# Decoder block: grouped-query attention, then a gated feed-forward with LoRA

A Trainium2 kernel in raw Bass, and a series of changes to it. Each change is traced through the code, then its result is given.

The kernel runs a normalised token stream through 64 attention slots, one per pair of key-value head and batch row, and then through 24 up-projection steps with a rank-2 LoRA term and the down projection. Most fp32 matmul operands are held as a high and a low part, and `three` adds three matmuls to make one product. In a slot the tensor engine writes scores, the vector engine masks them and takes the maximum, the scalar engine exponentiates, and gpsimd scales by the reciprocal; the tensor engine then transposes into PSUM bank 4, the scalar and vector engines split that into `pT_h` and `pT_l`, and the products go through banks 5 and 6 into `xres`. Slots run as 2 leading ones, a body of 16 taken 3 times, and a tail that also starts the feed-forward. All order between the engines comes from hand-written semaphore counts, with `at` turning a slot's count into a per-turn value.

## The inputs

The reference program's inputs, by name, type and shape:

~~~text
x: float32 [8, 128, 512]
ctx_4096: float32 [8, 128, 512]
mask_BxSxS2_ff0: float32 [8, 128, 128]
L0_attn_w1: float32 [512, 512]
L0_attn_w2: float32 [512, 512]
L0_attn_b2: float32 [512]
L0_attn_sparse_mask: float32 [512, 512]
L0_xattn_wq: float32 [512, 4096]
L0_xattn_wk: float32 [512, 1024]
L0_xattn_wv: float32 [512, 1024]
L0_xattn_wo: float32 [4096, 512]
L0_ffn_w1q: float32 [1376, 128]
L0_ffn_a1: float32 [2, 512]
L0_ffn_b1: float32 [1376, 2]
L0_ffn_w3q: float32 [1376, 128]
L0_ffn_a3: float32 [2, 512]
L0_ffn_b3: float32 [1376, 2]
L0_ffn_w2q: float32 [512, 344]
L0_ffn_a2: float32 [2, 1376]
L0_ffn_b2: float32 [512, 2]
~~~

## The kernel

This version passes the check below. Parts that the changes do not touch are left out, as marked.

~~~python
from contextlib import ExitStack
import numpy as np
import concourse.bass as bass
from concourse import mybir
F32 = mybir.dt.float32
F32R = mybir.dt.float32r
ALU = mybir.AluOpType
ACT = mybir.ActivationFunctionType
AX = mybir.AxisListType
P = 128
B, S, D = 8, 128, 512
KC = D // P
TOK = B * S
HALF = TOK // 2
QH, KV, DK = 32, 8, 128
HG = QH // KV
FF = 1376
FQ = FF // 4
FT = (FQ + P - 1) // P
EPS = 1e-5
RANK = 2
LORA_SCALE = 0.5
STK = 96
LOWEST = -3.4e38
SLOTS = KV * B
TE = HG + 1
CH_A, CH_CTX = 8, 8
CH0 = CH_A + CH_CTX
CH_PAIR, CH_EVEN = 20, 11
NCH = CH0 + KV // 2 * CH_PAIR
WK, WQ = 0, 1
WV = WQ + HG
RING = 4
LAG = 3
FIRST, BODY = 2, 16
TURNS = 3
SPLIT_AT = [[[0], [1], [2], [3], [4, 5], [6, 7], [8], [9, 10]],
            [[0], [1], [2], [3], [4], [5], [6], [7, 8]]]
def first_chunk(g):
    return CH0 + CH_PAIR * (g // 2) + CH_EVEN * (g % 2)
# ... lines 41 to 48 left out
def tiles_of(n):
    if n == -1:
        return list(range(TE)) + [TE, TE + 1]
    half = {3: (n + 5) // 4, 0: (n + 4) // 4, 1: (n + 3) // 4, 2: (n + 2) // 4}[n % 4]
    if half >= 2 * KV:
        return []
    return [TE * half + e for e in {3: [0, 1], 0: [2], 1: [3], 2: [4]}[n % 4]]
def chunks_of(n):
    if n >= SLOTS - B:
        return []
    g = n // B + 1
    return [first_chunk(g) + i for i in SPLIT_AT[g % 2][n % B]]
def decoder_block(nc, stream, x, mask, consts, spmask, b2, w1q, w3q, w2q, a_cols, bg_rows, bu_rows,
                  a2_cols, b2_rows, out):
    with ExitStack() as ctx:
        def sem(name):
            return ctx.enter_context(nc.semaphore(name))
        def sb(scope, name, shape, dt=F32):
            return scope.enter_context(nc.sbuf_tensor(name, shape, dt))
        ps = ctx.enter_context(nc.psum_tensor("ps", [P, 8, 512], F32))
# ... lines 69 to 213 left out
        down, outd, stored = sem("down"), sem("outd"), [sem(f"stored{i}") for i in range(4)]
        def three(pe, dst, a_hi, a_lo, b_hi, b_lo, first, last):
            pe.matmul(dst, a_hi, b_hi, start=first, stop=False)
            pe.matmul(dst, a_hi, b_lo, start=False, stop=False)
            return pe.matmul(dst, a_lo, b_hi, start=False, stop=last)
        def f(ap):
            return ap.bitcast(F32)
        def at(value, per_turn, turn):
            return value if turn is None else turn * per_turn + value
# ... lines 223 to 237 left out
        def chunk_src(c):
            src = stg[:, c % RING, :]
            if c >= CH0 and place_of(c)[1][0] == "v":
                return src.rearrange("p (k c) -> p k c", k=KC)
            return src
        def values_of(n):
            b = n % B
            return (vo_h[:, b, :], vo_l[:, b, :]) if n // B % 2 else (ve_h[:, b % 2, :], ve_l[:, b % 2, :])
        def makes_values(n):
            return n < SLOTS and n // B % 2 == 0
        def value_count(n):
            return B * (n // (2 * B)) + (n % B + 1 if n // B % 2 == 0 else B)
        turns_a = [(1, 0), (1, 1)]
        for b in range(B + LAG):
            turns_a += [(1, b + 2)] * (b + 2 < B) + [(2, b - LAG)] * (b >= LAG)
        place_a = {t: i for i, t in enumerate(turns_a)}
        early_tiles = {B - 1: [0], B: [1, 2], B + 1: [3, 4], B + 2: [5, 6]}
        PRE = 4
        def early_chunks(b):
            rest = CH0 + CH_EVEN - CH_A - PRE
            return range(CH_A + PRE + rest * b // (B + LAG), CH_A + PRE + rest * (b + 1) // (B + LAG))
        UPS = FT * 4
        TAIL = SLOTS - B + 2
        LATE = TAIL + 2
        t3_bank = [7, 2, 7, 2, 7, 7, 7, 7]
        down_bank = [4, 5, 7, 4, 5, 7, 4, 0]
        def up_of(i):
            t = i % UPS // 4
            return i // UPS, t, i % 4, min(P, FQ - t * P)
        loop_slots = range(FIRST, FIRST + BODY)
        tail_slots = range(FIRST + BODY * TURNS, SLOTS + 2)
        TPT, CPT, VPT = TE * BODY // 4, CH_PAIR, B
        block = ctx.enter_context(nc.Block())
        @block.sync
        def _(sp):
            def load_chunk(c, turn=None, src=None):
                if c >= RING:
                    if c - RING < CH_A:
                        sp.wait_ge(wlo, c - RING + 1)
# ... lines 277 to 300 left out
            sp.wait_ge(tile_mm, TE * 2 * KV)
            sp.wait_ge(vmm, SLOTS // 2)
            sp.wait_ge(chunk_lo, NCH - CH_A)
            sp.dma_start(a_raw[:], a_cols.rearrange("(k p) c -> p k c", p=P)).then_inc(in_ff[0], 16)
            sp.dma_start(g1_raw[:], w1q).then_inc(in_ff[0], 16)
            sp.dma_start(g3_raw[:], w3q).then_inc(in_ff[0], 16)
            sp.dma_start(bg_raw[:], bg_rows).then_inc(in_ff[1], 16)
            sp.dma_start(bu_raw[:], bu_rows).then_inc(in_ff[1], 16)
            sp.dma_start(a2c[:], a2_cols).then_inc(in_ff[3], 16)
            sp.wait_ge(womm, SLOTS - B)
            sp.dma_start(g2_raw[:, 0:FT - 1, :], w2q[0:(FT - 1) * P].rearrange("(t p) n -> p t n", p=P))\
              .then_inc(in_ff[2], 16)
            sp.dma_start(g2_raw[0:FQ - (FT - 1) * P, FT - 1, :], w2q[(FT - 1) * P:FQ]).then_inc(in_ff[2], 16)
            sp.dma_start(bd_raw[:], b2_rows).then_inc(in_ff[2], 16)
            for b in range(B):
                sp.wait_ge(outd, b + 1)
# ... lines 317 to 320 left out
        def _(pe):
# ... lines 322 to 391 left out
            def slot(n, turn=None):
                b, g = n % B, n // B
                if n < SLOTS:
                    pe.wait_ge(q_lo, at(n + 1, BODY, turn))
                    if n >= 2:
                        pe.wait_ge(masked, at(n - 1, BODY, turn))
                    for h in range(HG):
                        mm = three(pe, ps[:, n % 2, h * P:(h + 1) * P],
                                   qs_h[:, 1 + h, :], qs_l[:, 1 + h, :],
                                   qs_h[:, 0, :], qs_l[:, 0, :], True, True)
                    mm.then_inc(scored, 1)
                for t in tiles_of(n):
                    project(t, turn)
                if 1 <= n <= SLOTS:
                    pe.wait_ge(normd, at(n, BODY, turn))
                    if n >= 2:
                        pe.wait_ge(pT_lod, at(n - 1, BODY, turn))
                    for h in range(HG):
                        mm = pe.transpose(ps[:, 4, h * P:(h + 1) * P], pr[:, (n - 1) % 2, h, :], ident)
                    mm.then_inc(pT, 1)
                if TAIL + 2 <= n <= SLOTS:
                    transpose_c(n - TAIL - 2)
                if n >= 2:
                    m = n - 2
                    pe.wait_ge(o_lod, at(m + 1, BODY, turn))
                    pe.wait_ge(chunk_lo, at(first_chunk(m // B + 1) - CH_A, CPT, turn))
                    if m >= 1:
                        pe.wait_ge(accd, at(m, BODY, turn))
                    for h in range(HG):
                        cols = slice(h * P, (h + 1) * P)
                        mm = three(pe, ps[:, 6, :], o_h[:, cols], o_l[:, cols],
                                   wo_h[:, (m // B) % 2, h, :], wo_l[:, (m // B) % 2, h, :],
                                   h == 0, h == HG - 1)
                    mm.then_inc(womm, 1)
                if makes_values(n):
                    pe.wait_ge(chunk_lo, at(first_chunk(g) + WV + 2 - CH_A, CPT, turn))
                    if n >= 1:
                        pe.wait_ge(v_lod, at(value_count(n) - 1, VPT, turn))
                    cols = slice(b * S, (b + 1) * S)
                    for k in range(KC):
                        mm = three(pe, ps[:, 7, 0:2 * P], cT_h[:, k, cols], cT_l[:, k, cols],
                                   wv_h[:, k].rearrange("p g c -> p (g c)"),
                                   wv_l[:, k].rearrange("p g c -> p (g c)"), k == 0, k == KC - 1)
                    mm.then_inc(vmm, 1)
                if 1 <= n <= SLOTS:
                    m = n - 1
                    pe.wait_ge(pT_lod, at(m + 1, BODY, turn))
                    pe.wait_ge(v_lod, at(value_count(m), VPT, turn))
                    if m >= 1:
                        pe.wait_ge(o_lod, at(m, BODY, turn))
                    three(pe, ps[:, 5, :], *values_of(m), pT_h[:], pT_l[:], True, True).then_inc(pv, 1)
            def lora_in(hf):
                pe.wait_ge(a_lo, 1)
                pe.wait_ge(t3_lo, 4 * hf + 4)
                for k in range(KC):
                    mm = three(pe, ps[0:STK, 3 + hf, :], a_h[:, k, :], a_l[:, k, :],
                               xc_h[:, k, :], xc_l[:, k, :], k == 0, k == KC - 1)
                mm.then_inc(umm, 1)
            def up(i):
                hf, t, j, rows = up_of(i)
                cols = slice(j * FQ + t * P, j * FQ + t * P + rows)
                toks = slice(hf * HALF, (hf + 1) * HALF)
                if i == 0:
                    pe.wait_ge(g_lo, 4)
                if i % UPS == 0:
                    pe.wait_ge(xs_lod, hf + 1)
                if i >= 2:
                    pe.wait_ge(gated, i - 1)
                halves = ((0, g1_h, g1_l, bg_s, bg_lod), (1, g3_h, g3_l, bu_s, bu_lod))
                for s, w_h, w_l, _, _ in halves:
                    three(pe, ps[0:rows, 2 * s + i % 2, :], w_h[:, cols], w_l[:, cols], xs_h[:, toks],
                          xs_l[:, toks], True, False)
                if i % UPS == 0:
                    pe.wait_ge(u_lod, hf + 1)
                for s, _, _, rows_s, parts in halves:
                    if i == 0:
                        pe.wait_ge(parts, 1)
                    mm = pe.matmul(ps[0:rows, 2 * s + i % 2, :], rows_s[:, cols], u_s[:, toks],
                                   start=False, stop=True)
                mm.then_inc(gu, 1)
            def lora_out(hf):
                pe.wait_ge(seld, 1)
                pe.wait_ge(l_lod, hf + 1)
                if hf == 1:
                    pe.wait_ge(v3_lo, 1)
                for r in range(RANK):
                    pe.matmul(ps[0:STK, 6, :], sel[:, r, :], lo_h[:, r, :], start=(r == 0), stop=False)
                    mm = pe.matmul(ps[0:STK, 6, :], sel[:, r, :], lo_l[:, r, :], start=False,
                                   stop=(r == RANK - 1))
                mm.then_inc(vm, 1)
            def down_rows(b, t):
                if t == 0:
                    if b == 0:
                        pe.wait_ge(g2_lo, 1)
                    if 3 <= b < B - 1:
                        pe.wait_ge(outd, b - 2)
                    if b == B - 1:
                        pe.wait_ge(gated, 2 * UPS - 1)
                pe.wait_ge(gs_lod, FT * (b // 4) + t + 1)
                rows = min(P, FQ - t * P)
                cols = slice((b % 4) * S, (b % 4 + 1) * S)
                three(pe, ps[:, down_bank[b], :], gs_h[0:rows, t, cols], gs_l[0:rows, t, cols],
                      g2_h[0:rows, t, :], g2_l[0:rows, t, :], t == 0, False)
            def down_lora(b):
                pe.wait_ge(bd_lo, 1)
                pe.wait_ge(v3_lo, b // 4 + 1)
                cols = slice((b % 4) * S, (b % 4 + 1) * S)
# ... lines 499 to 513 left out
                up(i)
                if i == 3:
                    transpose_c(B - 2)
                if i == 5:
                    transpose_c(B - 1)
                if i == 7:
                    lora_in(1)
            for i in range(UPS, 2 * UPS):
                up(i)
                if i == UPS + 2:
                    lora_out(0)
                if i == UPS + 3:
                    for b in range(4):
                        for t in range(FT):
                            down_rows(b, t)
                        down_lora(b)
            for t in range(FT):
                for b in range(4, B):
                    down_rows(b, t)
            lora_out(1)
            for b in range(4, B):
                down_lora(b)
        @block.scalar
        def _(act):
            def chunk(c, turn=None):
                act.wait_ge(in_stg[c % RING], at(16 * (c // RING + 1), 16 * CPT // RING, turn))
                if c >= CH0:
                    g, (kind, i) = place_of(c)
                    if kind in "kq" and g >= 1:
                        e = 0 if kind == "k" else 1 + i
                        act.wait_ge(tile_mm, at(TE * (2 * g - 1) + e + 1, TPT, turn))
                    elif kind == "v" and g >= 2:
                        act.wait_ge(vmm, at(B * (g // 2), VPT, turn))
                    elif kind == "o" and g >= 2:
                        act.wait_ge(womm, at(B * (g - 1), BODY, turn))
                    elif kind == "o":
                        act.wait_ge(wprod, KC)
                act.copy(chunk_dst(c)[0], chunk_src(c)).then_inc(chunk_hi, 1)
            for c in range(CH_A):
                chunk(c)
            act.wait_ge(in_cst, 16)
            act.copy(ones[:], ones_raw).then_inc(ones_d, 1)
            act.wait_ge(in_b2, 16)
            act.wait_ge(ones_d, 1)
            act.copy(b2_s[:], b2_raw[:]).then_inc(b2_hi, 1)
            for m in range(KC):
                act.wait_ge(attd, m + 1)
                act.copy(at_h[:, m, :], atf[:, m, :]).then_inc(at_hid, 1)
            def split_a(norm, b):
                i = place_a[norm, b]
                act.wait_ge(tr, i + 1)
                act.copy(xT_h[:, :, b * S:(b + 1) * S],
                         ps[:, 4 + i % 2, :].rearrange("p (k t) -> p k t", k=KC)).then_inc(tr_hi, 1)
# ... lines 567 to 582 left out
            def split_q(n, turn):
                act.wait_ge(rope_add, at(TE * (n // 4) + TE, TPT, turn))
                if n >= 1:
                    act.wait_ge(scored, at(n, BODY, turn))
                act.copy(qs_h[:], qr[:, (n // 4) % 2, :, (n % 4) * P:(n % 4 + 1) * P]).then_inc(q_hi, 1)
            def split_c(b):
                act.wait_ge(t3, b + 1)
                if b >= 4:
                    act.wait_ge(umm, 1)
                act.copy(xc_h[:, :, (b % 4) * S:(b % 4 + 1) * S],
                         ps[:, t3_bank[b], :].rearrange("p (k t) -> p k t", k=KC)).then_inc(t3_hi, 1)
            def split_p(m, turn):
                act.wait_ge(pT, at(m + 1, BODY, turn))
                if m >= 1:
                    act.wait_ge(pv, at(m, BODY, turn))
                act.copy(pT_h[:], ps[:, 4, :]).then_inc(pT_hid, 1)
            def slot(n, turn=None):
                if n >= 2:
                    m = n - 2
                    act.wait_ge(pv, at(m + 1, BODY, turn))
                    if m >= 1:
                        act.wait_ge(womm, at(m, BODY, turn))
                    act.copy(o_h[:], ps[:, 5, :]).then_inc(o_hid, 1)
                if TAIL + 3 <= n <= SLOTS:
                    split_c(n - TAIL - 3)
                if n + 1 < SLOTS:
                    split_q(n + 1, turn)
                if LATE <= n <= SLOTS:
                    split_p(n - 1, turn)
                if n < SLOTS:
                    act.wait_ge(maxed, at(n + 1, BODY, turn))
                    for h in range(HG):
                        last = act.activation(pr[:, n % 2, h, :], pr[:, n % 2, h, :], ACT.Exp,
                                              bias=nmx[:, n % 2, h:h + 1], scale=1.0,
                                              accum_out=rs[:, n % 2, h:h + 1])
                    last.then_inc(expd, 1)
                if 1 <= n < LATE:
                    split_p(n - 1, turn)
                for c in chunks_of(n):
                    chunk(c, turn)
                if makes_values(n):
                    act.wait_ge(vmm, at(value_count(n), VPT, turn))
                    if n >= 2:
                        act.wait_ge(pv, at(n - 1, BODY, turn))
                    act.copy(values_of(n)[0], ps[:, 7, 0:P])
                    act.copy(values_of(n + B)[0], ps[:, 7, P:2 * P]).then_inc(v_hid, 1)
            def weights_hi(n):
                if n == TAIL + 2:
                    act.wait_ge(in_ff[0], 3 * 16)
                    act.copy(a_h[:], a_raw[:]).then_inc(a_hi, 1)
                    act.copy(g1_h[:], g1_raw[:]).then_inc(g_hi, 1)
                if n == TAIL + 3:
                    act.copy(g3_h[:], g3_raw[:]).then_inc(g_hi, 1)
                if n == TAIL + 4:
                    act.wait_ge(in_ff[1], 2 * 16)
                    act.copy(bg_s[:], bg_raw[:]).then_inc(bs_hi, 1)
                if n == TAIL + 5:
                    act.copy(bu_s[:], bu_raw[:]).then_inc(bs_hi, 1)
            def split_sum(hf):
                cols = slice(hf * HALF, (hf + 1) * HALF)
                act.wait_ge(xsum, 4 * hf + 4)
                act.copy(xs_h[:, cols], xs_f[:]).then_inc(xs_hid, 1)
                act.wait_ge(umm, hf + 1)
                act.mul(u_s[:, cols], ps[0:STK, 3 + hf, :], LORA_SCALE).then_inc(u_hid, 1)
            def silu(i):
                hf, t, j, rows = up_of(i)
                act.wait_ge(gu, i + 1)
                if i >= 2:
                    act.wait_ge(gated, i - 1)
                act.activation(sil[0:rows, i % 2, :], ps[0:rows, i % 2, :], ACT.Silu).then_inc(sild, 1)
            def weigh(i):
                hf, t, j, rows = up_of(i)
                act.wait_ge(gated, i + 1)
                if i % UPS == 1:
                    dst = lacc[hf][0:rows, RANK, :]
                else:
                    if i >= 5:
                        act.wait_ge(l_pool, i // 2 - 1 - hf)
                    dst = prod[0:rows, :]
                act.activation(dst, gate[0:rows, i % 2, :], ACT.Copy, scale=a2c[0:rows, t * 4 + j, 1:2])\
                   .then_inc(prodd, 1)
            def split_gs(hf, t):
                rows = min(P, FQ - t * P)
                act.wait_ge(gsd, (hf * FT + t + 1) * 3)
                if hf == 1:
                    act.wait_ge(down, 4)
                elif t == 0:
                    act.wait_ge(womm, SLOTS)
                act.copy(gs_h[0:rows, t, :], gsum[0:rows, t, :]).then_inc(gs_hid, 1)
            def split_lora(hf):
                act.wait_ge(l_sum, hf + 1)
                if hf == 1:
                    act.wait_ge(vm, 1)
                act.copy(lo_h[:], lacc[hf][:, 0:RANK, :]).then_inc(l_hid, 1)
            def split_v(hf):
                act.wait_ge(vm, hf + 1)
                if hf == 1:
                    act.wait_ge(down, 4)
                act.mul(v_s[:], ps[0:STK, 6, :], LORA_SCALE).then_inc(v3_hi, 1)
            split_q(0, None)
            for n in range(FIRST):
# ... lines 684 to 691 left out
            split_c(4)
            act.wait_ge(in_ff[3], 16)
            for i in range(2 * UPS):
                silu(i)
                if i % 2 and i < 2 * UPS - 1:
                    weigh(i)
                if i == 1:
                    split_c(5)
                if i == 3:
                    split_c(6)
                if i == 5:
                    split_c(7)
                    act.wait_ge(womm, SLOTS)
                    act.wait_ge(in_ff[2], 3 * 16)
                    act.copy(g2_h[:, 0:FT - 1, :], g2_raw[:, 0:FT - 1, :])
                    act.copy(g2_h[0:FQ - (FT - 1) * P, FT - 1, :], g2_raw[0:FQ - (FT - 1) * P, FT - 1, :])\
                       .then_inc(g2_hi, 1)
                if i == 7:
                    split_sum(1)
                    act.copy(bd_s[:], bd_raw[:]).then_inc(bd_hi, 1)
                    act.copy(sel[:], sel_raw.rearrange("p (r c) -> p r c", r=RANK)).then_inc(seld, 1)
                if i % 4 == 0 and i:
                    split_gs((i // 4 - 1) // FT, (i // 4 - 1) % FT)
                if i == UPS + 1:
                    split_lora(0)
                if i == UPS + 3:
                    split_v(0)
            split_gs(1, FT - 1)
            split_lora(1)
            split_v(1)
        @block.vector
        def _(dve):
            def norm_stats(norm, b):
                i = norm * B + b
                if i >= 2:
                    dve.wait_ge(agg, i - 1)
# ... lines 728 to 731 left out
                dve.tensor_scalar(vep[:, norm, b:b + 1], mv[:, norm, b, 1:2], EPS, None, ALU.add)\
                   .then_inc(vepd, 1)
            def apply_norm(dst, norm, b):
                return dve.tensor_scalar(dst, xres[:, b, :], mv[:, norm, b, 0:1],
                                         rstd[:, norm, b:b + 1], ALU.subtract, ALU.mult)
            def norm_a(norm, b):
                i = place_a[norm, b]
                dve.wait_ge(powd, b // 2 + 1 if norm == 1 else B // 2 + b + 1)
                if i >= 2:
                    dve.wait_ge(tr, i - 1)
                apply_norm(xn[:, i % 2, :], norm - 1, b).then_inc(xnd, 1)
            def split_a(norm, b):
# ... lines 744 to 746 left out
                dve.tensor_tensor(xT_l[:, :, cols], ps[:, 4 + i % 2, :].rearrange("p (k t) -> p k t", k=KC),
                                  f(xT_h[:, :, cols]), ALU.subtract).then_inc(tr_lo, 1)
            for c in range(CH_A):
                dve.wait_ge(chunk_hi, c + 1)
                hi, lo = chunk_dst(c)
                dve.tensor_tensor(lo, stg[:, c % RING, :], f(hi), ALU.subtract).then_inc(wlo, 1)
                if c in (3, 4):
                    dve.wait_ge(in_x[c - 3], 16)
# ... lines 755 to 764 left out
            for m in range(KC):
                dve.wait_ge(wprod, m + 1)
                dve.tensor_tensor(atf[:, m, :], ps[:, m, :], spm[:, m, :], ALU.mult).then_inc(attd, 1)
            for m in range(KC):
                dve.wait_ge(at_hid, m + 1)
# ... lines 770 to 775 left out
            def rope(t, turn):
                half, e = t // TE, t % TE
                dve.wait_ge(tile_mm, at(t + 1, TPT, turn))
                if half >= 2:
                    dve.wait_ge(q_lo, at(4 * half - 4, BODY, turn))
                if t >= 2:
                    dve.wait_ge(rope_add, at(t - 1, TPT, turn))
                src = ps[:, 2 + t % 2, :].rearrange("p (b s) -> p b s", b=4)
                dst = rot[:, t % 2, :].rearrange("p (b s) -> p b s", b=4)
                h = DK // 2
                def table(lo, hi, tab):
                    return tab[lo:hi, :].rearrange("p (a s) -> p a s", a=1).to_broadcast([hi - lo, 4, S])
                dve.tensor_tensor(qr[:, half % 2, e, :].rearrange("p (b s) -> p b s", b=4), src,
                                  table(0, DK, cosT), ALU.mult)
                dve.tensor_tensor(dst[0:h], src[h:DK], table(h, DK, sinT), ALU.mult)
                dve.tensor_tensor(dst[h:DK], src[0:h], table(0, h, sinT), ALU.mult).then_inc(rope_mul, 1)
            for b in range(B + LAG):
                if b >= LAG:
# ... lines 794 to 813 left out
            def split_sum(hf):
                cols = slice(hf * HALF, (hf + 1) * HALF)
                dve.wait_ge(xs_hid, hf + 1)
                dve.tensor_tensor(xs_l[:, cols], xs_f[:], f(xs_h[:, cols]), ALU.subtract)\
                   .then_inc(xs_lod, 1)
                dve.wait_ge(u_hid, hf + 1)
                dve.scalar_tensor_tensor(out=u_s[32:64, cols], in0=ps[32:64, 3 + hf, :], scalar=LORA_SCALE,
                                         in1=f(u_s[32:64, cols]), op0=ALU.mult, op1=ALU.subtract)\
                   .then_inc(u_lod, 1)
            def split_p(m, turn):
                dve.wait_ge(pT_hid, at(m + 1, BODY, turn))
                dve.tensor_tensor(pT_l[:], ps[:, 4, :], f(pT_h[:]), ALU.subtract).then_inc(pT_lod, 1)
            def split_c(b):
                cols = slice((b % 4) * S, (b % 4 + 1) * S)
                dve.wait_ge(t3_hi, b + 1)
                dve.tensor_tensor(xc_l[:, :, cols], ps[:, t3_bank[b], :].rearrange("p (k t) -> p k t", k=KC),
                                  f(xc_h[:, :, cols]), ALU.subtract).then_inc(t3_lo, 1)
                if b == 4:
                    dve.wait_ge(xs_lod, 1)
                dve.tensor_reduce(xs_f[:, cols], ps[:, t3_bank[b], :].rearrange("p (k t) -> p t k", k=KC),
                                  AX.X, ALU.add).then_inc(xsum, 1)
            def slot(n, turn=None):
                b = n % B
                if n >= 2:
                    dve.wait_ge(o_hid, at(n - 1, BODY, turn))
                if n < SLOTS:
                    if n >= 2:
                        dve.wait_ge(pT, at(n - 1, BODY, turn))
                    dve.wait_ge(scored, at(n + 1, BODY, turn))
                if n >= 2:
                    dve.tensor_tensor(o_l[:], ps[:, 5, :], f(o_h[:]), ALU.subtract).then_inc(o_lod, 1)
                if n < SLOTS:
                    for h in range(HG):
                        last = dve.tensor_tensor_reduce(pr[:, n % 2, h, :], ps[:, n % 2, h * P:(h + 1) * P],
                                                        maskq[:, b, :], 1.0, LOWEST, ALU.add, ALU.max,
                                                        mx[:, n % 2, h:h + 1])
                    last.then_inc(masked, 1)
                    dve.wait_ge(masked, at(n + 1, BODY, turn))
                    dve.tensor_scalar(nmx[:, n % 2, :], mx[:, n % 2, :], -1.0, None, ALU.mult)\
                       .then_inc(maxed, 1)
                if n == SLOTS + 1:
                    split_sum(0)
                if LATE <= n <= SLOTS:
                    split_p(n - 1, turn)
                if n >= TAIL + 3:
                    split_c(n - TAIL - 3)
                if n < SLOTS:
                    dve.wait_ge(expd, at(n + 1, BODY, turn))
                    if n >= 2:
                        dve.wait_ge(normd, at(n - 1, BODY, turn))
                    dve.reciprocal(rc[:, n % 2, :], rs[:, n % 2, :]).then_inc(recd, 1)
                if 1 <= n < LATE:
                    split_p(n - 1, turn)
                for t in tiles_of(n):
                    rope(t, turn)
                if n >= 2:
                    m = n - 2
                    dve.wait_ge(womm, at(m + 1, BODY, turn))
                    if m >= B:
                        dve.wait_ge(accd, at(m - B + 1, BODY, turn))
                    dve.tensor_tensor(xres[:, m % B, :], ps[:, 6, :], xres[:, m % B, :], ALU.add)\
                       .then_inc(accd, 1)
                    if n >= TAIL:
                        dve.wait_ge(accd, n - 1)
                        norm_stats(2, n - TAIL)
                if makes_values(n):
                    dve.wait_ge(v_hid, at(value_count(n), VPT, turn))
                    for i in range(2):
                        hi, lo = values_of(n + B * i)
                        last = dve.tensor_tensor(lo, ps[:, 7, i * P:(i + 1) * P], f(hi), ALU.subtract)
                    last.then_inc(v_lod, 1)
            def norm_c(b):
                dve.wait_ge(powd, B // 2 + B + 1 + b)
                if b >= 2:
                    dve.wait_ge(t3, b - 1)
                elif b == 0:
                    dve.wait_ge(tile_mm, TE * 2 * KV)
                apply_norm(xn3[:, b % 2, :], 2, b).then_inc(xnd, 1)
            def stack_lo(stk, raw, src, count, done):
                dve.wait_ge(src, count)
                dve.tensor_tensor(stk[64:STK, :], raw[64:STK, :], f(stk[64:STK, :]), ALU.subtract)\
                   .then_inc(done, 1)
            def gate_up(i):
                hf, t, j, rows = up_of(i)
                dst = gsum[0:rows, t, :] if j == 0 else gate[0:rows, i % 2, :]
                dve.wait_ge(sild, i + 1)
                if j == 0 and hf == 1:
                    dve.wait_ge(gs_lod, t + 1)
                if j and i >= 3:
                    dve.wait_ge(gsd, 3 * (i // 4) + max(j - 2, 0))
                    if j % 2:
                        dve.wait_ge(prodd, i // 2)
                dve.tensor_tensor(dst, ps[0:rows, 2 + i % 2, :], sil[0:rows, i % 2, :], ALU.mult)\
                   .then_inc(gated, 1)
                dve.wait_ge(gated, i + 1)
                for r in range(RANK):
                    if r == 1 and i % 2 and i < 2 * UPS - 1:
                        continue
                    c = a2c[0:rows, t * 4 + j, r:r + 1]
                    if i % UPS == 0:
                        dve.tensor_scalar(lacc[hf][:, r, :], dst, c, None, ALU.mult).then_inc(l_dve, 1)
                    else:
                        dve.wait_ge(l_dve, 3 * (i // 2) + (0 if r == 0 else -1) + (i % 2) * (1 + r))
                        dve.scalar_tensor_tensor(out=lacc[hf][0:rows, r, :], in0=dst, scalar=c,
                                                 in1=lacc[hf][0:rows, r, :], op0=ALU.mult, op1=ALU.add)\
                           .then_inc(l_dve, 1)
            def split_gs(hf, t):
                rows = min(P, FQ - t * P)
                dve.wait_ge(gs_hid, hf * FT + t + 1)
                dve.tensor_tensor(gs_l[0:rows, t, :], gsum[0:rows, t, :], f(gs_h[0:rows, t, :]),
                                  ALU.subtract).then_inc(gs_lod, 1)
            def sum_lora(hf):
                dve.wait_ge(l_dve, (hf + 1) * UPS * 3 // 2 + hf)
                dve.wait_ge(l_pool, (hf + 1) * (UPS // 2 - 1) - hf)
                dve.tensor_tensor(lacc[hf][:, 1, :], lacc[hf][:, 1, :], lacc[hf][:, RANK, :], ALU.add)\
                   .then_inc(l_sum, 1)
            def split_lora(hf):
                dve.wait_ge(l_hid, hf + 1)
                dve.tensor_tensor(lo_l[:], lacc[hf][:, 0:RANK, :], f(lo_h[:]), ALU.subtract)\
                   .then_inc(l_lod, 1)
            def split_v(hf):
                dve.wait_ge(v3_hi, hf + 1)
                dve.scalar_tensor_tensor(out=v_s[32:64, :], in0=ps[32:64, 6, :], scalar=LORA_SCALE,
                                         in1=f(v_s[32:64, :]), op0=ALU.mult, op1=ALU.subtract)\
                   .then_inc(v3_lo, 1)
            def add_out(b):
                dve.wait_ge(down, b + 1)
                if b >= 4:
                    dve.wait_ge(stored[b % 4], 16)
                dve.tensor_tensor(ost[:, b % 4, :], ps[:, down_bank[b], :], xres[:, b, :], ALU.add)\
                   .then_inc(outd, 1)
# ... lines 945 to 950 left out
            for n in tail_slots:
                slot(n)
                if n >= TAIL + 1:
                    norm_c(n - TAIL - 1)
                if n == TAIL + 3:
                    dve.wait_ge(a_hi, 1)
                    dve.tensor_tensor(a_l[:], a_raw[:], f(a_h[:]), ALU.subtract).then_inc(a_lo, 1)
                if n == SLOTS + 1:
                    stack_lo(bu_s, bu_raw, bs_hi, 2, bu_lod)
            dve.wait_ge(in_ff[3], 16)
            for i in range(2 * UPS):
                if i % 4 == 1 and i > 1:
                    split_gs((i // 4 - 1) // FT, (i // 4 - 1) % FT)
                gate_up(i)
                if i == 0:
                    norm_c(B - 1)
                if i == 1:
                    split_c(5)
                if i == 3:
                    split_c(6)
                if i == 5:
                    split_c(7)
                if i == 7:
                    split_sum(1)
                    stack_lo(bd_s, bd_raw, bd_hi, 1, bd_lo)
                if i == UPS:
                    sum_lora(0)
                if i == UPS + 1:
                    split_lora(0)
                if i == UPS + 3:
                    split_v(0)
                    for b in range(4):
                        add_out(b)
            sum_lora(1)
            split_gs(1, FT - 1)
            split_lora(1)
            split_v(1)
            for b in range(4, B):
                add_out(b)
        @block.gpsimd
        def _(pool):
            def chunk(c, turn=None):
                pool.wait_ge(chunk_hi, at(c + 1, CPT, turn))
                hi, lo = chunk_dst(c)
                pool.tensor_tensor(lo, chunk_src(c), f(hi), ALU.subtract).then_inc(chunk_lo, 1)
            pool.wait_ge(in_cst, 16)
            def inverse_a(i):
                pool.wait_ge(vepd, 2 * i + 2)
                pool.tensor_tensor(rstd[:, 0, 2 * i:2 * i + 2], vep[:, 0, 2 * i:2 * i + 2],
                                   minus_half[:, 0:2], ALU.pow).then_inc(powd, 1)
            def add_rope(t, turn):
                half, e = t // TE, t % TE
                pool.wait_ge(rope_mul, at(t + 1, TPT, turn))
                pool.tensor_tensor(qr[:, half % 2, e, :], qr[:, half % 2, e, :], rot[:, t % 2, :], ALU.add)\
                    .then_inc(rope_add, 1)
            def split_q(n, turn):
                pool.wait_ge(q_hi, at(n + 1, BODY, turn))
                pool.tensor_tensor(qs_l[:], qr[:, (n // 4) % 2, :, (n % 4) * P:(n % 4 + 1) * P],
                                   f(qs_h[:]), ALU.subtract).then_inc(q_lo, 1)
            inverse_a(0)
            inverse_a(1)
            for c in range(CH_A, CH_A + PRE):
                chunk(c)
            for b in range(B + LAG):
# ... lines 1015 to 1020 left out
                if 1 <= b <= B:
                    pool.wait_ge(vepd, B + b)
                    pool.tensor_tensor(rstd[:, 1, b - 1:b], vep[:, 1, b - 1:b], minus_half[:, 0:1], ALU.pow)\
                        .then_inc(powd, 1)
                for c in early_chunks(b):
                    chunk(c)
                for t in early_tiles.get(b, []):
                    add_rope(t, None)
                    if t == TE - 1:
                        split_q(0, None)
            def slot(n, turn=None):
                if n + 1 < SLOTS:
                    split_q(n + 1, turn)
                if n < SLOTS:
                    pool.wait_ge(recd, at(n + 1, BODY, turn))
                    pool.tensor_tensor(pr[:, n % 2], pr[:, n % 2],
                                       rc[:, n % 2, :].rearrange("p (h a) -> p h a", a=1)
                                       .to_broadcast([P, HG, P]), ALU.mult).then_inc(normd, 1)
                for c in chunks_of(n):
                    chunk(c, turn)
                for t in tiles_of(n):
                    add_rope(t, turn)
# ... lines 1043 to 1047 left out
            def inverse_c(b):
                pool.wait_ge(vepd, 2 * B + b + 1)
                pool.tensor_tensor(rstd[:, 2, b:b + 1], vep[:, 2, b:b + 1], minus_half[:, 0:1], ALU.pow)\
                    .then_inc(powd, 1)
            for n in tail_slots:
                slot(n)
                if TAIL + 3 <= n <= SLOTS:
                    i, piece = divmod(n - TAIL - 3, 2)
                    hi, lo, raw = ((g1_h, g1_l, g1_raw), (g3_h, g3_l, g3_raw))[i]
                    cols = slice(piece * FF // 2, (piece + 1) * FF // 2)
                    pool.wait_ge(g_hi, i + 1)
                    pool.tensor_tensor(lo[:, cols], raw[:, cols], f(hi[:, cols]), ALU.subtract)\
                        .then_inc(g_lo, 1)
                if n >= TAIL:
                    inverse_c(n - TAIL)
                if n == SLOTS:
                    pool.wait_ge(powd, B // 2 + 2 * B - 1)
                    pool.wait_ge(bs_hi, 1)
                    pool.tensor_tensor(bg_s[64:STK, :], bg_raw[64:STK, :], f(bg_s[64:STK, :]), ALU.subtract)\
                        .then_inc(bg_lod, 1)
                    pool.wait_ge(bg_lod, 1)
            for i in range(2 * UPS):
                hf, t, j, rows = up_of(i)
                if j:
                    pool.wait_ge(gated, i + 1)
                    if i > 1:
                        pool.wait_ge(gsd, 3 * (i // 4) + j - 1)
                    pool.tensor_tensor(gsum[0:rows, t, :], gsum[0:rows, t, :], gate[0:rows, i % 2, :],
                                       ALU.add).then_inc(gsd, 1)
                if i % 2 and i % UPS != 1 and i < 2 * UPS - 1:
                    pool.wait_ge(prodd, (i + 1) // 2)
                    if i > 3:
                        pool.wait_ge(l_pool, i // 2 - 1 - hf)
                    pool.tensor_tensor(lacc[hf][0:rows, RANK, :], lacc[hf][0:rows, RANK, :], prod[0:rows, :],
                                       ALU.add).then_inc(l_pool, 1)
                if i == 4:
                    r = FQ - (FT - 1) * P
                    pool.wait_ge(g2_hi, 1)
                    pool.tensor_tensor(g2_l[:, 0:FT - 1, :], g2_raw[:, 0:FT - 1, :],
                                       f(g2_h[:, 0:FT - 1, :]), ALU.subtract)
                    pool.tensor_tensor(g2_l[0:r, FT - 1, :], g2_raw[0:r, FT - 1, :],
                                       f(g2_h[0:r, FT - 1, :]), ALU.subtract).then_inc(g2_lo, 1)
def _rope_tables():
    inv = 1.0 / 10000.0 ** (np.arange(0, DK, 2, dtype=np.float32) / np.float32(DK))
    ang = np.arange(S, dtype=np.float32)[None, :] * inv.astype(np.float32)[:, None]
    share = np.float64(DK) ** -0.25
    c, s = np.cos(ang.astype(np.float32)) * share, np.sin(ang.astype(np.float32)) * share
    return np.concatenate([c, c]).astype(np.float32), np.concatenate([s, -s]).astype(np.float32)
def _stack(rows, at_row):
    st = np.zeros((STK, rows.shape[1]), rows.dtype)
    for g in range(3):
        st[32 * g + at_row:32 * g + at_row + RANK] = rows
    return st
def kernel(x, ctx_4096, mask_BxSxS2_ff0, L0_attn_w1, L0_attn_w2, L0_attn_b2, L0_attn_sparse_mask,
# ... lines 1102 to 1115 left out
    def heads(w):
        w = a(w)
        return w.reshape(KC, P, -1, P).transpose(2, 1, 0, 3).reshape(-1, P, KC * P)
# ... lines 1119 to 1151 left out
    for name, v in arrays.items():
        v = np.ascontiguousarray(v)
        given[f"in_{name}"] = v
        args.append(nc.dram_tensor(f"in_{name}", v.shape, mybir.dt.from_np(v.dtype), kind="ExternalInput").ap())
    args.append(nc.dram_tensor("out", (B, S, D), F32, kind="ExternalOutput").ap())
# ... lines 1157 to 1160 left out
~~~

## The check

Each version is built for the chip and then run in the instruction-level simulator with its race detector on. The run must end, and the outputs must be finite and agree with the reference within bounds. A version can fail by a data race (a PSUM bank conflict among them), a semaphore race, a deadlock, NaN or inf, wrong values, a read of memory that it has not written, or a refusal by the build. The simulator fills memory that was never written with NaN and refuses most reads of bytes that still belong to an earlier tile.

## Change 1, to the kernel above

~~~diff
--- before.py
+++ after.py
@@ -1061,11 +1061,9 @@
                 if n >= TAIL:
                     inverse_c(n - TAIL)
                 if n == SLOTS:
-                    pool.wait_ge(powd, B // 2 + 2 * B - 1)
                     pool.wait_ge(bs_hi, 1)
                     pool.tensor_tensor(bg_s[64:STK, :], bg_raw[64:STK, :], f(bg_s[64:STK, :]), ALU.subtract)\
                         .then_inc(bg_lod, 1)
-                    pool.wait_ge(bg_lod, 1)
             for i in range(2 * UPS):
                 hf, t, j, rows = up_of(i)
                 if j:
~~~

The change removes two waits from the gpsimd engine at `n == SLOTS`: the one on `powd` before the low rows of `bg_s` are formed, and the one on `bg_lod` after. Two things are to be checked: whether every reader of `bg_s` is still ordered behind that subtraction by `bg_lod`, and whether `norm_c` is still ordered behind each write of `rstd` by `powd`.

`up(0)` on the tensor engine runs `pe.wait_ge(parts, 1)` for `bg_lod` before its matmul on `bg_s`, and later calls follow on that queue. The subtraction still carries `.then_inc(bg_lod, 1)`, so its readers stay ordered. `norm_c(b)` waits for `powd` at 13 + b: the first two norms account for `B // 2 + B` = 12, and `inverse_c(0)` to `inverse_c(b)` give b + 1. Each wait still covers its write of `rstd`.

What remains is the gpsimd queue. At n = 64 `inverse_c(6)` covers 128 partitions, and its completion is the nineteenth `powd`, the count of the removed line. The subtraction behind it starts at partition 64 and now waits only for `bs_hi` 1, raised by the scalar copy of `bg_s`. GPSIMD Engine Reference in the Trainium skill says that a core starts the next instruction once its own share is done. As the race detector counts them, shares start at an instruction's first partition, so core 0 reads partitions 64 to 79 of `bg_raw` while core 4 may still read them in `vep`. Two cores reading the same sixteen partitions at once can corrupt data: a race. `inverse_c(7)` meets the subtraction the same way, later.

Verdict: it fails with a data race.

Result: the version failed with a data race.

~~~text
RaceCondition: Serialization hazard (Pool instruction with Q7 core 4 reading SBUF partitions 64-79 then Pool instruction with Q7 core 0 reading SBUF partitions 64-79): the earlier instruction is Pool instruction #332 and engine Pool is only synchronized with Pool instructions through #328 when the current instruction issues; two Q7 cores both reading, or both writing, the same 16 SBUF partitions at the same time can corrupt data and hang the Pool engine (seen on trn2 hardware). Make the Pool engine wait for the earlier instruction's completion before it issues the current one.
Earlier instruction:
I-6100 :  PL TensorTensor wait:S[vepd]>=23 out=[dt.float32@rstd_set+22:[[24, 128], [1, 1]]] in=[dt.float32@vep_set+22:[[24, 128], [1, 1]], dt.float32@cst_set+704:[[712, 128], [1, 1]]] op=AluOpType.pow  update:S[powd]++1
Current instruction:
[cut]
~~~

## Change 2, to the kernel above

~~~diff
--- before.py
+++ after.py
@@ -616,8 +616,11 @@
                                               bias=nmx[:, n % 2, h:h + 1], scale=1.0,
                                               accum_out=rs[:, n % 2, h:h + 1])
                     last.then_inc(expd, 1)
-                if 1 <= n < LATE:
-                    split_p(n - 1, turn)
+                if 1 <= n <= SLOTS:
+                    act.wait_ge(pT, at(n, BODY, turn))
+                    if n >= 2:
+                        act.wait_ge(pv, at(n - 1, BODY, turn))
+                    act.copy(pT_h[:], ps[:, 4, :]).then_inc(pT_hid, 1)
                 for c in chunks_of(n):
                     chunk(c, turn)
                 if makes_values(n):
@@ -635,9 +638,9 @@
                     act.copy(g3_h[:], g3_raw[:]).then_inc(g_hi, 1)
                 if n == TAIL + 4:
                     act.wait_ge(in_ff[1], 2 * 16)
-                    act.copy(bg_s[:], bg_raw[:]).then_inc(bs_hi, 1)
+                    act.mul(bg_s[:], bg_raw[:], 0.5).then_inc(bs_hi, 1)
                 if n == TAIL + 5:
-                    act.copy(bu_s[:], bu_raw[:]).then_inc(bs_hi, 1)
+                    act.mul(bu_s[:], bu_raw[:], 0.5).then_inc(bs_hi, 1)
             def split_sum(hf):
                 cols = slice(hf * HALF, (hf + 1) * HALF)
                 act.wait_ge(xsum, 4 * hf + 4)
~~~

On the scalar engine, `slot` now copies bank 4 into `pT_h` inline for `n` from 1 to `SLOTS` where it called `split_p` below `LATE`, and `bg_s` and `bu_s` take half of their raw rows. Two things are to be checked: whether `pT_h` is written and `pT_hid` raised once per slot, and whether the stacked rows still give `up` the full LoRA product.

`LATE` is 60, and `slot` still calls `split_p(n - 1, turn)` before the exponentials for `LATE <= n <= SLOTS`. For n from 1 to 59 the new lines stand alone. At n = 60 `split_p(59)` waits for `pT` 60 and `pv` 59, copies, and raises `pT_hid` to 60. After the exponentials the new lines repeat those two waits, already met, and read bank 4 again. The vector engine, released by `pT_hid` 60, reads `ps[:, 4, :]` in its own `split_p(59)`. The last vector work awaited by the scalar engine is `maxed` 61, raised before that call. Nothing orders the two reads, and PSUM — Partial Sum Buffer in the Trainium skill counts reads by two engines of one bank and quadrant as a collision: a data race. The repeat also rewrites `pT_h` under that read and lifts `pT_hid` to 61, a slot too soon for `split_p(60)`.

`act.mul` halves all 96 stacked rows, but rows 64 to 95 then become raw minus half. Against the high part of `u_s` the two halves restore the leading product; only correction terms shrink. The collision comes first, in slot 60.

Verdict: it fails with a data race.

Result: the version failed with a data race.

~~~text
PsumBankConflict: PSUM bank conflict (core 0): Activation READ(ps) and the earlier DVE READ(ps) both use PSUM bank 4, partitions 0-31, and nothing orders them: the earlier instruction is DVE instruction #1194 and engine Activation is only synchronized with DVE instructions through #1193. Two engines may not access one 2048-byte PSUM bank within the same 32-partition quadrant at the same time, reads included and whether or not their bytes overlap (here partitions 0-127 on DVE and 0-127 on Activation): the bank is one single-ported RAM per partition and the hardware does not arbitrate. On trn2 the NEFF runs to completion and NRT reports TRAINIUM_NC_ERROR_TYPE_PSUM_COLLISION (NRT_EXEC_COMPLETED_WITH_ERR, code 1004), a colliding read can return corrupted data and a colliding Activation or DVE write is mostly dropped; measured for every pairing of a PE write, an Activation read or write and a DVE read or write in one block, clean across quadrants and across banks. Order the two with a semaphore wait, or put them on different banks. (neuron-cc's scheduler fences such pairs, in a pass concourse does not run; Tile serializes the accesses to each PSUM bank.)
[cut]
~~~

## Change 3, to the kernel above

~~~diff
--- before.py
+++ after.py
@@ -828,8 +828,6 @@
                 dve.wait_ge(t3_hi, b + 1)
                 dve.tensor_tensor(xc_l[:, :, cols], ps[:, t3_bank[b], :].rearrange("p (k t) -> p k t", k=KC),
                                   f(xc_h[:, :, cols]), ALU.subtract).then_inc(t3_lo, 1)
-                if b == 4:
-                    dve.wait_ge(xs_lod, 1)
                 dve.tensor_reduce(xs_f[:, cols], ps[:, t3_bank[b], :].rearrange("p (k t) -> p t k", k=KC),
                                   AX.X, ALU.add).then_inc(xsum, 1)
             def slot(n, turn=None):
@@ -1065,7 +1063,6 @@
                     pool.wait_ge(bs_hi, 1)
                     pool.tensor_tensor(bg_s[64:STK, :], bg_raw[64:STK, :], f(bg_s[64:STK, :]), ALU.subtract)\
                         .then_inc(bg_lod, 1)
-                    pool.wait_ge(bg_lod, 1)
             for i in range(2 * UPS):
                 hf, t, j, rows = up_of(i)
                 if j:
~~~

The change removes the vector engine's wait on `xs_lod` before `split_c(4)` reduces into `xs_f`, and the gpsimd engine's wait on `bg_lod` after it forms the low rows of `bg_s`. Two things are to be checked: whether both reads of the first half's `xs_f` are ordered before that reduction overwrites it, and whether every reader of `bg_s` is ordered behind `bg_lod`.

The vector engine's `slot(65)` runs `split_sum(0)` and then `split_c(4)`. The first half's `xs_f` is read by the scalar copy into `xs_h`, which raises `xs_hid`, and by the vector subtraction into `xs_l`, which raises `xs_lod`. `dve.wait_ge(xs_hid, hf + 1)` covers the first read. Between the subtraction and the `dve.tensor_reduce` into columns 0 to 127 of `xs_f`, the queue waits for `u_hid` 1 and `t3_hi` 5, both raised by the scalar engine, and never for `xs_lod`. The overwrite has no semaphore order behind the second read: a data race. Perhaps only the detector's rule is broken there, since VectorE: DVE Perf Modes in the Trainium skill draws the next instruction issuing after the last input is consumed, and two instructions lie between.

`up(0)` waits for `bg_lod` 1 before it reads `bg_s`, so its readers are ordered. A second fault is that `inverse_c(7)` may now start with core 4 reading partitions 64 to 79 while core 0 still subtracts there. It waits for `vepd` 24, raised by `norm_stats(2, 7)` behind the reduction, so the `xs_f` fault is met first.

Verdict: it fails with a data race.

Result: the version failed with a data race.

~~~text
RaceCondition: Single-core race (core 0)
WRITE(xs_f) without proper synchronization with prior op READ(xs_f) which is DVE instruction #1269, but this WRITE is only synchronized with DVE instructions through #1265.
Prior Instruction I-5348 : DVE TensorTensor wait:S[xs_hid]>=1 out=[dt.float32r@xs_l_set:[[1024, 128], [1, 512]]] in=[dt.float32@xs_f_set:[[512, 128], [1, 512]], dt.float32@xs_h_set:[[1024, 128], [1, 512]]] op=AluOpType.subtract  update:S[xs_lod]++1
Current Instruction I-5353 : DVE TensorReduce out=[dt.float32@xs_f_set:[[512, 128], [1, 128]]] in=[dt.float32@ps_set+3584:[[4096, 128], [1, 128], [128, 4]]] op=AluOpType.add axis=AxisListType.X  update:S[xsum]++1
~~~

## Change 4, to the kernel above

~~~diff
--- before.py
+++ after.py
@@ -258,12 +258,14 @@
             return range(CH_A + PRE + rest * b // (B + LAG), CH_A + PRE + rest * (b + 1) // (B + LAG))
         UPS = FT * 4
         TAIL = SLOTS - B + 2
-        LATE = TAIL + 2
+        LATE = TAIL + 1
         t3_bank = [7, 2, 7, 2, 7, 7, 7, 7]
         down_bank = [4, 5, 7, 4, 5, 7, 4, 0]
         def up_of(i):
             t = i % UPS // 4
             return i // UPS, t, i % 4, min(P, FQ - t * P)
+        def weighed(i):
+            return 3 * (i // 2) + 2 + i % 2
         loop_slots = range(FIRST, FIRST + BODY)
         tail_slots = range(FIRST + BODY * TURNS, SLOTS + 2)
         TPT, CPT, VPT = TE * BODY // 4, CH_PAIR, B
@@ -520,9 +522,9 @@
                     lora_in(1)
             for i in range(UPS, 2 * UPS):
                 up(i)
-                if i == UPS + 2:
+                if i == UPS + 3:
                     lora_out(0)
-                if i == UPS + 3:
+                if i == UPS + 4:
                     for b in range(4):
                         for t in range(FT):
                             down_rows(b, t)
@@ -638,6 +640,13 @@
                     act.copy(bg_s[:], bg_raw[:]).then_inc(bs_hi, 1)
                 if n == TAIL + 5:
                     act.copy(bu_s[:], bu_raw[:]).then_inc(bs_hi, 1)
+                if n == SLOTS:
+                    act.wait_ge(womm, SLOTS - B)
+                    act.wait_ge(in_ff[2], 3 * 16)
+                    act.copy(bd_s[:], bd_raw[:]).then_inc(bd_hi, 1)
+                    act.copy(g2_h[:, 0:FT - 1, :], g2_raw[:, 0:FT - 1, :])
+                    act.copy(g2_h[0:FQ - (FT - 1) * P, FT - 1, :], g2_raw[0:FQ - (FT - 1) * P, FT - 1, :])\
+                       .then_inc(g2_hi, 1)
             def split_sum(hf):
                 cols = slice(hf * HALF, (hf + 1) * HALF)
                 act.wait_ge(xsum, 4 * hf + 4)
@@ -701,21 +710,15 @@
                     split_c(6)
                 if i == 5:
                     split_c(7)
-                    act.wait_ge(womm, SLOTS)
-                    act.wait_ge(in_ff[2], 3 * 16)
-                    act.copy(g2_h[:, 0:FT - 1, :], g2_raw[:, 0:FT - 1, :])
-                    act.copy(g2_h[0:FQ - (FT - 1) * P, FT - 1, :], g2_raw[0:FQ - (FT - 1) * P, FT - 1, :])\
-                       .then_inc(g2_hi, 1)
                 if i == 7:
                     split_sum(1)
-                    act.copy(bd_s[:], bd_raw[:]).then_inc(bd_hi, 1)
                     act.copy(sel[:], sel_raw.rearrange("p (r c) -> p r c", r=RANK)).then_inc(seld, 1)
+                if i == UPS + 1:
+                    split_lora(0)
+                if i == UPS + 4:
+                    split_v(0)
                 if i % 4 == 0 and i:
                     split_gs((i // 4 - 1) // FT, (i // 4 - 1) % FT)
-                if i == UPS + 1:
-                    split_lora(0)
-                if i == UPS + 3:
-                    split_v(0)
             split_gs(1, FT - 1)
             split_lora(1)
             split_v(1)
@@ -893,28 +896,36 @@
                 dve.wait_ge(src, count)
                 dve.tensor_tensor(stk[64:STK, :], raw[64:STK, :], f(stk[64:STK, :]), ALU.subtract)\
                    .then_inc(done, 1)
+            def gated_tile(i):
+                hf, t, j, rows = up_of(i)
+                return gsum[0:rows, t, :] if j == 0 else gate[0:rows, i % 2, :]
             def gate_up(i):
                 hf, t, j, rows = up_of(i)
-                dst = gsum[0:rows, t, :] if j == 0 else gate[0:rows, i % 2, :]
                 dve.wait_ge(sild, i + 1)
                 if j == 0 and hf == 1:
                     dve.wait_ge(gs_lod, t + 1)
+                if i >= 3:
+                    dve.wait_ge(l_dve, weighed(i - 2))
                 if j and i >= 3:
                     dve.wait_ge(gsd, 3 * (i // 4) + max(j - 2, 0))
                     if j % 2:
                         dve.wait_ge(prodd, i // 2)
-                dve.tensor_tensor(dst, ps[0:rows, 2 + i % 2, :], sil[0:rows, i % 2, :], ALU.mult)\
+                dve.tensor_tensor(gated_tile(i), ps[0:rows, 2 + i % 2, :], sil[0:rows, i % 2, :], ALU.mult)\
                    .then_inc(gated, 1)
+            def weigh(i):
+                hf, t, j, rows = up_of(i)
                 dve.wait_ge(gated, i + 1)
                 for r in range(RANK):
                     if r == 1 and i % 2 and i < 2 * UPS - 1:
                         continue
                     c = a2c[0:rows, t * 4 + j, r:r + 1]
                     if i % UPS == 0:
-                        dve.tensor_scalar(lacc[hf][:, r, :], dst, c, None, ALU.mult).then_inc(l_dve, 1)
+                        dve.tensor_scalar(lacc[hf][:, r, :], gated_tile(i), c, None, ALU.mult)\
+                           .then_inc(l_dve, 1)
                     else:
-                        dve.wait_ge(l_dve, 3 * (i // 2) + (0 if r == 0 else -1) + (i % 2) * (1 + r))
-                        dve.scalar_tensor_tensor(out=lacc[hf][0:rows, r, :], in0=dst, scalar=c,
+                        dve.wait_ge(l_dve, weighed(i - 2 if r and i % 2 == 0 else i - 1)
+                                    - (r == 0 and i % 2))
+                        dve.scalar_tensor_tensor(out=lacc[hf][0:rows, r, :], in0=gated_tile(i), scalar=c,
                                                  in1=lacc[hf][0:rows, r, :], op0=ALU.mult, op1=ALU.add)\
                            .then_inc(l_dve, 1)
             def split_gs(hf, t):
@@ -957,11 +968,14 @@
                     dve.tensor_tensor(a_l[:], a_raw[:], f(a_h[:]), ALU.subtract).then_inc(a_lo, 1)
                 if n == SLOTS + 1:
                     stack_lo(bu_s, bu_raw, bs_hi, 2, bu_lod)
+                    stack_lo(bd_s, bd_raw, bd_hi, 1, bd_lo)
             dve.wait_ge(in_ff[3], 16)
             for i in range(2 * UPS):
+                gate_up(i)
+                if i:
+                    weigh(i - 1)
                 if i % 4 == 1 and i > 1:
                     split_gs((i // 4 - 1) // FT, (i // 4 - 1) % FT)
-                gate_up(i)
                 if i == 0:
                     norm_c(B - 1)
                 if i == 1:
@@ -972,12 +986,11 @@
                     split_c(7)
                 if i == 7:
                     split_sum(1)
-                    stack_lo(bd_s, bd_raw, bd_hi, 1, bd_lo)
                 if i == UPS:
                     sum_lora(0)
                 if i == UPS + 1:
                     split_lora(0)
-                if i == UPS + 3:
+                if i == UPS + 4:
                     split_v(0)
                     for b in range(4):
                         add_out(b)
~~~

The change lowers `LATE`, runs the vector engine's weighing one step behind `gate_up`, copies `g2_h` and `bd_s` earlier, and shifts `lora_out(0)`, `split_v(0)` and the first down products. Two things are to be checked: whether the bytes of `g2_h` are free once `womm` reaches `SLOTS - B`, and whether `l_dve` reaches every count that `gate_up`, `weigh` and `sum_lora` wait for.

The new lines wait for `womm` 56 and `in_ff[2]` 48 before they write `g2_h`, and the sync engine also loads `g2_raw` from `womm` 56, so the source is ready. Who held the bytes of `g2_h` before is fixed by an allocation not printed; what breaks does not rest on it.

`weigh` raises `l_dve` twice for even i and once for odd i below 23. `gate_up(i)` waits for `weighed(i - 2)`, given after `gate_up(i - 1)`, and `sum_lora(0)` waits for 18, reached by `weigh(11)`. The loop ends with `weigh(22)`, at 12 × 2 + 11 = 35, while `sum_lora(1)` waits for 37. That would block the vector engine after the last step.

An earlier fault comes at i = 1. The vector queue now holds `gate_up(1)`, which raises `gated` to 2, and behind it `weigh(0)`, which reads `gated_tile(0)`, that is `gsum[0:rows, 0, :]`, once for each r. On gpsimd the step i = 1 waits only for `gated` 2, because `if i > 1` skips `gsd`, and adds into that same `gsum` slice in place. Nothing orders the write behind those reads, so it is a data race.

Verdict: it fails with a data race.

Result: the version failed with a data race.

~~~text
RaceCondition: Single-core race (core 0)
WRITE(gsum) without proper synchronization with prior op READ(gsum) which is DVE instruction #1284, but this WRITE is only synchronized with DVE instructions through #1282.
Prior Instruction I-5382 : DVE TensorScalarPtr out=[dt.float32@lacc0_set+512:[[1536, 128], [1, 512]]] in=[dt.float32@gsum_set:[[1536, 128], [1, 512]], dt.float32@a2c_set+1:[[24, 128], [1, 1]]] op0=AluOpType.mult reverse0=False op1=AluOpType.bypass reverse1=False apply_transpose=False is_tensor_scalar_addr=False is_scalar_tensor_tensor=False is_tensor_tensor_scan=False negate_second_output=False  update:S[l_dve]++1
[cut]
~~~

## Change 5, to the kernel above

~~~diff
--- before.py
+++ after.py
@@ -258,7 +258,7 @@
             return range(CH_A + PRE + rest * b // (B + LAG), CH_A + PRE + rest * (b + 1) // (B + LAG))
         UPS = FT * 4
         TAIL = SLOTS - B + 2
-        LATE = TAIL + 2
+        LATE = TAIL + 1
         t3_bank = [7, 2, 7, 2, 7, 7, 7, 7]
         down_bank = [4, 5, 7, 4, 5, 7, 4, 0]
         def up_of(i):
~~~

The change lowers `LATE` by one, so at `n == TAIL + 1` the scalar engine runs `split_p` before its exponentials and the vector engine before its reciprocal. Two things are to be checked: whether the waits on `pT`, `pv` and `pT_hid` at that slot can be met without work placed behind them, and whether both engines still run `split_p` once for each slot.

`LATE` becomes 59, so slot 59 is the one that moves. The scalar engine's `split_p(58)` waits for `pT` 59 and `pv` 58. `pv` 58 was already awaited for `o_h` at the head of the slot; tensor slot 58 raises it after `pT_lod` 58. `pT` 59 comes from tensor slot 59 after `normd` 59 and `pT_lod` 58, and `normd` 59 needs `recd` 59 and `expd` 59, all work of slot 58. The scores ahead of it need `q_lo` 60 and `masked` 58, from slots 58 and 57. None of this needs `expd` 60. The vector engine raises `maxed` 60 before its `split_p(58)`, which waits only for `pT_hid` 59; the exponentials then follow, and `expd` 60 frees the reciprocal.

On both engines the two conditions cover n = 59 to 64 and n = 1 to 58, which gives 64 calls, m = 0 to 63, so `pT_hid` and `pT_lod` each reach 64. `pT_h` is rewritten only after `pv` 58, the vector read of bank 4 follows `pT_hid` 59, and the next transposes wait for `pT_lod` 59. Both places hold.

Verdict: it passes the check.

Result: the version passed the check.

## Change 6, to the kernel above

~~~diff
--- before.py
+++ after.py
@@ -853,17 +853,14 @@
                        .then_inc(maxed, 1)
                 if n == SLOTS + 1:
                     split_sum(0)
-                if LATE <= n <= SLOTS:
-                    split_p(n - 1, turn)
-                if n >= TAIL + 3:
-                    split_c(n - TAIL - 3)
                 if n < SLOTS:
                     dve.wait_ge(expd, at(n + 1, BODY, turn))
                     if n >= 2:
                         dve.wait_ge(normd, at(n - 1, BODY, turn))
                     dve.reciprocal(rc[:, n % 2, :], rs[:, n % 2, :]).then_inc(recd, 1)
-                if 1 <= n < LATE:
-                    split_p(n - 1, turn)
+                if 1 <= n <= SLOTS:
+                    dve.wait_ge(pT_hid, at(n, BODY, turn))
+                    dve.tensor_tensor(pT_l[:], ps[:, 4, :], f(pT_h[:]), ALU.subtract).then_inc(pT_lod, 1)
                 for t in tiles_of(n):
                     rope(t, turn)
                 if n >= 2:
~~~

In the vector engine's `slot`, the calls to `split_p` and `split_c` are removed, and the subtraction into `pT_l` is written inline after the reciprocal for `n` from 1 to `SLOTS`. Two things are to be checked: whether `pT_lod` still rises in time for the tail slots, and whether `xc_l`, `xs_f`, `t3_lo` and `xsum` still receive all that `lora_in` and `split_sum` need.

At n = 60 to 63 the vector engine now waits for `expd` n + 1 and `normd` n - 1 before `pT_hid` n. The scalar engine runs `split_p(n - 1)` before its exponentials, and `maxed` n + 1 is raised earlier in the same vector slot. `pT` n needs `normd` n and `pT_lod` n - 1, from slot n - 1. At n = 64 no reciprocal intervenes. By itself, then, the move costs `pT_lod` no raise: there is still one per slot.

On the vector engine `split_c` alone raises `t3_lo` and `xsum`. The removed call, at n = 61 to 65, ran tiles 0 to 4; only `split_c(5)`, `split_c(6)` and `split_c(7)` remain, so both counts can reach 3 at most. `lora_in(0)` on the tensor engine needs `t3_lo` 4, and `up(0)` needs `xs_lod` 1. The latter comes from the vector engine's `split_sum(0)`, behind `xs_hid` 1, which the scalar engine raises after `xsum` 4. Even the three remaining calls stand behind `gate_up(1)`, which needs `sild` 2, hence `gu` 2 from `up(1)`. The remaining raises stand behind work that waits for them. The body of `transpose_c`, which is not printed, may stop the tensor engine sooner, but no queue can get past these waits: a deadlock.

Verdict: it deadlocks.

Result: the version deadlocked.

~~~text
DeadlockException: Deadlock detected!
simulate(): machine quiescent with 19 timeline(s) still parked — deadlock:
  Core 0: PE waits for DVE, DVE waits for PE.
  The program has branches, so an instruction said to be still to come may never run.
  Core 0: PE is stuck at I-2575 (Matmult, ke
~~~

## Change 7, on top of change 5

~~~diff
--- before.py
+++ after.py
@@ -616,8 +616,11 @@
                                               bias=nmx[:, n % 2, h:h + 1], scale=1.0,
                                               accum_out=rs[:, n % 2, h:h + 1])
                     last.then_inc(expd, 1)
-                if 1 <= n < LATE:
-                    split_p(n - 1, turn)
+                if 1 <= n <= SLOTS:
+                    act.wait_ge(pT, at(n, BODY, turn))
+                    if n >= 2:
+                        act.wait_ge(pv, at(n - 1, BODY, turn))
+                    act.copy(pT_h[:], ps[:, 4, :]).then_inc(pT_hid, 1)
                 for c in chunks_of(n):
                     chunk(c, turn)
                 if makes_values(n):
@@ -635,9 +638,9 @@
                     act.copy(g3_h[:], g3_raw[:]).then_inc(g_hi, 1)
                 if n == TAIL + 4:
                     act.wait_ge(in_ff[1], 2 * 16)
-                    act.copy(bg_s[:], bg_raw[:]).then_inc(bs_hi, 1)
+                    act.mul(bg_s[:], bg_raw[:], 0.5).then_inc(bs_hi, 1)
                 if n == TAIL + 5:
-                    act.copy(bu_s[:], bu_raw[:]).then_inc(bs_hi, 1)
+                    act.mul(bu_s[:], bu_raw[:], 0.5).then_inc(bs_hi, 1)
             def split_sum(hf):
                 cols = slice(hf * HALF, (hf + 1) * HALF)
                 act.wait_ge(xsum, 4 * hf + 4)
~~~

With `LATE` at `TAIL + 1`, the scalar engine's `slot` copies bank 4 into `pT_h` inline for `n` from 1 to `SLOTS` after the exponentials, and `bg_s` and `bu_s` take half their raw rows. Two things are to be checked: whether the stacked rows still give `up` the full LoRA product, and whether `pT_hid` counts one write of `pT_h` per slot.

`act.mul` leaves half of the raw values in all 96 rows of `bg_s` and `bu_s`. The gpsimd subtraction and `stack_lo` then set rows 64 to 95 to raw minus half, the other half. `u_s` holds its scaled high part in rows 0 to 31 and 64 to 95, and the remainder in rows 32 to 63. The two halves add up to the whole leading product, while the remainder gets half its weight. `up` thus loses part of the correction terms, not the product.

In the version it starts from, `LATE` is 59, and the call `split_p(n - 1, turn)` before the exponentials stays for n = 59 to 64. At n = 59 it raises `pT_hid` to 59; the new lines then repeat its waits, `pT` 59 and `pv` 58, both met, and copy bank 4 again. Released by `pT_hid` 59, the vector engine reads `ps[:, 4, :]` in `split_p(58)`. The scalar engine has waited for vector work only through `maxed` 60, raised before that read. Two engines read one PSUM bank unordered, which the hardware does not arbitrate: a data race. `pT_h` is also rewritten under that read, and `pT_hid` reaches 60 a slot early.

Verdict: it fails with a data race.

Result: the version failed with a data race.

~~~text
PsumBankConflict: PSUM bank conflict (core 0): Activation READ(ps) and the earlier DVE READ(ps) both use PSUM bank 4, partitions 0-31, and nothing orders them: the earlier instruction is DVE instruction #1177 and engine Activation is only synchronized with DVE instructions through #1176. Two engines may not access one 2048-byte PSUM bank within the same 32-partition quadrant at the same time, reads included and whether or not their bytes overlap (here partitions 0-127 on DVE and 0-127 on Activation): the bank is one single-ported RAM per partition and the hardware does not arbitrate. On trn2 the NEFF runs to completion and NRT reports TRAINIUM_NC_ERROR_TYPE_PSUM_COLLISION (NRT_EXEC_COMPLETED_WITH_ERR, code 1004), a colliding read can return corrupted data and a colliding Activation or DVE write is mostly dropped; measured for every pairing of a PE write, an Activation read or write and a DVE read or write in one block, clean across quadrants and across banks. Order the two with a semaphore wait, or put them on different banks. (neuron-cc's scheduler fences such pairs, in a pass concourse does not run; Tile serializes the accesses to each PSUM bank.)
[cut]
~~~
